# A change to a kernel

A Trainium2 kernel in raw Bass. Each change is traced through the code before it is run; then its result is given, and at the end why.

## The inputs

From the reference program:

~~~python
kernel_name = 'mk_gnn_ffn_d2_gnn_r8_99e1e2'
~~~

The reference program's inputs, by name, type and shape:

~~~text
x: float32 [1250, 512]
src: int32 [20000]
dst: int32 [20000]
L0_gnn_W: float32 [512, 1536]
L0_ffn_gate_w: float32 [512, 8]
L0_ffn_w1: float32 [8, 512, 256]
L0_ffn_w2: float32 [8, 256, 256]
L0_ffn_w3: float32 [8, 256, 512]
L0_ffn_n1: float32 [8, 256]
L0_ffn_n2: float32 [8, 256]
L1_gnn_W: float32 [512, 512]
L1_gnn_b: float32 [512]
L1_gnn_gamma: float32 [512]
L1_gnn_beta: float32 [512]
L1_ffn_w_gating: float32 [512, 6]
L1_ffn_gamma: float32 [512]
L1_ffn_w1: float32 [6, 512, 256]
L1_ffn_w2: float32 [6, 256, 512]
~~~

## The kernel

This version passes the check below. Parts that the changes do not touch are left out, as marked.

~~~python
from contextlib import ExitStack
import concourse.bass as bass
from concourse import mybir
F32 = mybir.dt.float32
BF16 = mybir.dt.bfloat16
I32 = mybir.dt.int32
U32 = mybir.dt.uint32
U16 = mybir.dt.uint16
ALU = mybir.AluOpType
ACT = mybir.ActivationFunctionType
X_AXIS = mybir.AxisListType.X
N, E = 1250, 20000
P, T = 125, 10
D, C = 512, 4
HEADS, DH = 8, 64
EP, ET = 125, 160
HALF = N // 2
# ... lines 18 to 21 left out
NEG = -1.0e30
# ... lines 23 to 25 left out
MT0 = (K0 * N + E0 * (TM - 1)) // TM
E1, H1 = 6, 256
MT1 = (N + E1 * (TM - 1)) // TM
LANES = 3
LN_EPS, RMS_EPS, GATE_EPS = 1e-5, 1e-6, 1e-9
assert E == EP * ET and N == P * T and MT0 % LANES == 0 and MT1 % LANES == 0
# ... lines 32 to 37 stand in the diff
def gnn_moe_kernel(nc, x, src, dst, L0_gnn_W, L0_ffn_gate_w, L0_ffn_w1, L0_ffn_w2, L0_ffn_w3,
                   L0_ffn_n1, L0_ffn_n2, L1_gnn_W, L1_gnn_b, L1_gnn_gamma, L1_gnn_beta,
                   L1_ffn_w_gating, L1_ffn_gamma, L1_ffn_w1, L1_ffn_w2, out):
    counts_d = nc.dram_tensor("counts_d", (N, N), F32).ap()
    logs_d = nc.dram_tensor("logs_d", (N, N), F32).ap()
    slots0_d = nc.dram_tensor("slots0_d", (MT0 * TM, D), F32).ap()
    slots1_d = nc.dram_tensor("slots1_d", (MT1 * TM, D), F32).ap()
    made0_d = nc.dram_tensor("made0_d", (MT0 * TM, D), F32).ap()
    made1_d = nc.dram_tensor("made1_d", (MT1 * TM, D), F32).ap()
    with ExitStack() as ctx:
        def sb(name, shape, dt=F32):
            return ctx.enter_context(nc.sbuf_tensor(name, shape, dt))
        def sem(name):
            return ctx.enter_context(nc.semaphore(name))
        X = sb("X", [P, T, D])
        XN = sb("XN", [P, T, D])
        XT = sb("XT", [128, C, N])
        R_W = sb("R_W", [128, 6144])
        R_B = sb("R_B", [128, 22500])
        R_A = sb("R_A", [128, 7680])
        Wqkv = R_W[:, :].rearrange("p (c n) -> p c n", c=C)
# ... lines 59 to 68 stand in the diff
        iota_dst = R_B[0:EP, 1820:1820 + 64].bitcast(U16)[:, 0:P]
        raw_idx = R_B[0:80, 2000:2500].bitcast(I32).rearrange("p (k e) -> p k e", k=2)
        idx_f = R_B[0:80, 2500:3250].rearrange("p (k e) -> p k e", k=3)
        src_f = R_B[0:80, 3250:3500]
        upper = R_B[0:80, 3500:3750]
        span_diag = R_B[0:80, 3750:4070].rearrange("p (k q) -> p k q", k=4)
        span_tmp = R_B[0:T, 4100:4100 + 5 * ET].rearrange("p (k t) -> p k t", k=5)
        packed = R_A[0:P, 0:HALF].bitcast(I32)
        unpacked = R_A[0:P, 650:650 + N].bitcast(I32)
        CT = R_A[0:P, 1900:1900 + N]
        lnCT = R_A[0:P, 3150:3150 + N]
        penalty = R_A[0:P, 4400:4400 + N]
        stage = R_A[0:P, 5650:5650 + N].rearrange("p (i n) -> p i n", i=T)
        idxT = R_B[0:EP, 6300:6300 + 3 * ET].rearrange("p (k t) -> p k t", k=3)
        win = R_B[0:EP, 6800:6800 + 3 * GEN_WIN].rearrange("p (k t) -> p k t", k=3)
        zero_rows = R_B[:, 7000:7512]
        ln_stage = R_B[0:P, 12500:12500 + N].rearrange("p (i n) -> p i n", i=T)
        sumCT = R_B[0:P, 5000:5000 + N]
        W1E = R_B[:, 0:8192].rearrange("p (e n) -> p e n", e=E0)
        W2E = R_B[:, 8192:12288].rearrange("p (e n) -> p e n", e=E0)
        W3E = R_B[:, 14308:22500].rearrange("p (e n) -> p e n", e=E0)
        N1B = R_W[:, 0:2048]
        N2B = R_W[:, 2048:4096]
        WG = R_W[:, 4096:6144].rearrange("p (c n) -> p c n", c=C)
        def lane(off, n):
            return [R_A[:, 2560 * k + off:2560 * k + off + n] for k in range(LANES)]
# ... lines 95 to 97 left out
        CS_B = XN[:, :, :].rearrange("p i d -> p (i d)")[:, 0:C * N].rearrange("p (i n) -> p i n", i=C)
        CS_C = R_B[0:P, 10000:10000 + (T - 2 * C) * N].rearrange("p (i n) -> p i n", i=T - 2 * C)
        counts_of = [part[:, i, :] for part, n in ((CS_A, C), (CS_B, C), (CS_C, T - 2 * C)) for i in range(n)]
        HS = [R_B[0:P, 12544 + D * i:12544 + D * i + D] for i in range(T)]
        BIAS, GAMMA, BETA = (R_B[:, 6144 + 512 * k:6656 + 512 * k] for k in range(3))
        AGG = [R_A[0:P, 512 * k:512 * k + 512] for k in range(2)]
        AGT = [R_A[:, 1024 + 512 * k:1536 + 512 * k].rearrange("p (c n) -> p c n", c=C) for k in range(2)]
        HG = [R_A[0:P, 2048 + 512 * k:2560 + 512 * k] for k in range(2)]
        XM = [R_W[0:P, D * i:D * i + D] for i in range(8)] + [R_A[0:P, 3072 + D * k:3072 + D * k + D] for k in range(2)]
        W1B = R_B[:, 0:6144].rearrange("p (e n) -> p e n", e=E1)
        GAM1 = R_B[:, 7680:8192]
# ... lines 109 to 118 stand in the diff
        ctl_f = sb("ctl_f", [1, 32])
        ctl = sb("ctl", [1, 32], I32)
        deg_in = sb("deg_in", [P, T])
        deg_part = sb("deg_part", [P, T])
        deg_out = sb("deg_out", [P, T])
        has_edge = sb("has_edge", [P, T])
# ... lines 125 to 133 stand in the diff
        half_pow = sb("half_pow", [128, T])
        before = sb("before", [128, 128])
        ones = sb("ones", [128, 128])
        gate_w = sb("gate_w", [128, C, 8])
        logits = R_A[0:P, 6900:6980].rearrange("p (a b) -> p a b", a=10)
        top = R_A[0:P, 6980:7060].rearrange("p (a b) -> p a b", a=10)
        top_i = R_A[0:P, 7060:7140].bitcast(U32).rearrange("p (a b) -> p a b", a=10)
        pick = R_A[0:P, 7140:7160].rearrange("p (a b) -> p a b", a=10)
        iota8 = sb("iota8", [P, 8])
        iotaT = sb("iotaT", [1, MT0])
        mask = R_A[0:P, 7160:7400].rearrange("p (a b c) -> p a b c", a=3, b=10)
        place = R_A[0:128, 7400:7480].rearrange("p (a b) -> p a b", a=10)
        cnt = sb("cnt", [128, 5, 8])
        cnt_i = sb("cnt_i", [128, 8], I32)
        owner = R_B[0:1, 12288:12288 + 8 * MT0].rearrange("p (t e) -> p t e", e=8)
# ... lines 149 to 153 left out
        sq = [R_B[:, 12544 + H0 * k:12544 + H0 * k + H0] for k in range(LANES)]
        ssum = sb("ssum", [128, LANES])
        rms = sb("rms", [128, LANES])
        ps = ctx.enter_context(nc.psum_tensor("ps", [128, 8 * 512], F32))
        def bank(b, rows=128, cols=512, off=0):
            return ps[0:rows, 512 * b + off:512 * b + off + cols]
        normed = [XN[:, i, :] for i in range(T)]
        names = """x_in edges_in w_in wg_in consts zero_made zeros_out
            idx_step idx_turned span_step diag_made span_sums ctl_sums ctl_ready
            win_made hot slots_free gen_win gen_hot gen_free gen_step
# ... lines 164 to 177 stand in the diff
            out_done pool_chain rows_added degi_made"""
        s = {n: sem(n) for n in names.split()}
        rows_in = [sem(f"rows_in{k}") for k in range(T)]
# ... lines 181 to 187 stand in the diff
        z_in = [s["z_in0"], s["z_in1"], s["z_in2"]]
        yy_out = [s["yy_out0"], s["yy_out1"], s["yy_out2"]]
        @block.sync
        def _(sp):
            sp.dma_start(raw_idx[:, 0, :], dst.rearrange("(q e) -> q e", q=80)).then_inc(S("edges_in"), 16)
            sp.dma_start(raw_idx[:, 1, :], src.rearrange("(q e) -> q e", q=80)).then_inc(S("edges_in"), 16)
            sp.dma_start(X[:, :, :], x.rearrange("(i p) d -> p i d", p=P)).then_inc(S("x_in"), 16)
# ... lines 195 to 197 left out
            for d, n in ((slots0_d, MT0), (slots1_d, MT1)):
                sp.dma_start(d.rearrange("(t p) d -> p t d", p=TM),
                             zero_rows.unsqueeze(1).to_broadcast([TM, n, D])).then_inc(S("zeros_out"), 16)
            def store_counts(b):
                sp.wait_ge(S("ct_moved"), 3 * b + 3)
                sp.dma_start(counts_d[:, bass.ds(b * P, P)].rearrange("(i p) d -> p i d", p=P),
                             stage).then_inc(S("counts_out"), 16)
                sp.wait_ge(S("lnct_moved"), 3 * b + 3)
                sp.dma_start(logs_d[:, bass.ds(b * P, P)].rearrange("(i p) d -> p i d", p=P),
# ... lines 207 to 230 stand in the diff
                             L0_ffn_w1[e].rearrange("(c p) n -> p c n", c=C)).then_inc(S("w1e_in"), 16)
            for n_, dest in ((L0_ffn_n1, N1B), (L0_ffn_n2, N2B)):
                sp.dma_start(dest, n_.rearrange("e h -> (e h)").partition_broadcast(128)).then_inc(S("nrm_in"), 16)
            for e in range(E0):
# ... lines 235 to 237 left out
            def mix_loads(slots, made, groups, ins, turned, outs, moved, meanwhile=None):
                def load(t, k, wait):
                    if wait is not None:
                        sp.wait_ge(turned, wait)
                    sp.dma_start(xs[k][:, :], slots[bass.ds(t * TM, TM), :]).then_inc(ins[k], 16)
                def store(t, k, g):
                    sp.wait_ge(moved, g * LANES + k + 1)
                    sp.dma_start(made[bass.ds(t * TM, TM), :], ys[k][:, :]).then_inc(outs[k], 16)
                for k in range(LANES):
                    load(k, k, None)
                with sp.Fori(0, groups - 1) as g:
# ... lines 249 to 257 left out
            sp.wait_ge(S("counts_out"), 16 * T)
            sp.dma_start(CS_A, counts_d[0:C * P, :].rearrange("(i p) d -> p i d", p=P)).then_inc(S("counts_in"), 16)
# ... lines 260 to 266 left out
            sp.dma_start(CS_C, counts_d[2 * C * P:N, :].rearrange("(i p) d -> p i d", p=P)).then_inc(S("counts_in"), 16)
# ... lines 268 to 283 left out
            for i in range(T):
                sp.wait_ge(S("x_stored"), i + 1)
                sp.dma_start(out[P * i:P * i + P, :], X[:, i, :]).then_inc(S("out_done"), 16)
# ... lines 287 to 289 left out
        def _(pe):
# ... lines 291 to 315 left out
            def count_window(g0, tiles, buf, *sems):
                count_group(g0, buf, *sems, first=True)
                with pe.Fori(1, tiles // GROUP - 1) as k:
                    count_group(g0 + k * GROUP, buf, *sems)
                count_group(g0 + (tiles - GROUP), buf, *sems, last=True)
# ... lines 321 to 380 left out
            for part in (1, 0):
                for j in range(4):
                    for q, (a, z) in enumerate(PIECES):
                        above_zero(pe, S("qk_moved"), n - 3)
                        for c in range(C):
                            w = part * D + j * 128
                            ins = pe.matmul(bank(2 + n % 4, 128, z - a), Wqkv[:, c, w:w + 128], XT[:, c, a:z],
                                            start=c == 0, stop=c == C - 1)
                        ins.then_inc(S("qk_made"), 1)
                        n += 1
            for i in range(T):
                above_zero(pe, S("v_moved"), i - 1)
                for c in range(C):
                    ins = pe.matmul(bank(i % 2, P), XT[:, c, i * P:i * P + P], Wqkv[:, c, 2 * D:3 * D],
                                    start=c == 0, stop=c == C - 1)
# ... lines 396 to 443 stand in the diff
                pe.matmul(bank(3, P, 8 * T), before[0:P, 0:P], m, start=True, stop=True)
                pe.matmul(bank(3, 128, 8 * T, 128), ones[0:P, :], m, start=True, stop=True,
                          skip_group_check=True).then_inc(made, 1)
# ... lines 447 to 453 left out
            def turn_lane(k, bk, source, n, turned, rows_=TM):
                for c in range(n):
                    ins = pe.transpose(bank(bk, 128, rows_, c * rows_), source[:, c * 128:c * 128 + 128],
                                       ident[0:rows_, 0:rows_])
                ins.then_inc(turned, 1)
            def expert_product(k, bk, lhs, weights, e, n, width, made):
                for c in range(n):
                    ins = pe.matmul(bank(bk, TM, width), lhs[:, c * TM:c * TM + TM],
                                    weights.rearrange("p e n -> p (e n)")[:, bass.ds(e * (n * width) + c * width, width)],
# ... lines 463 to 550 left out
        def _(act):
# ... lines 552 to 587 left out
            with act.Else():
                counts_and_logs(0)
                with act.Fori(1, T) as b:
# ... lines 591 to 594 left out
            def move_rows(n0):
                for i in range(T):
                    act.wait_ge(S("xt_turned"), n0 + i + 1)
                    act.activation(XT[:, :, i * P:i * P + P],
                                   bank(i % 2, 128, C * P).rearrange("p (c n) -> p c n", c=C), ACT.Copy)\
# ... lines 600 to 603 left out
            for part in (1, 0):
                for j in range(4):
                    for q, (a, z) in enumerate(PIECES):
                        act.wait_ge(S("qk_made"), n + 1)
# ... lines 608 to 651 stand in the diff
            def mix0(g):
                lanes_ = range(LANES)
                for k in lanes_:
                    act.wait_ge(S("xs_turned"), g * LANES + k + 1)
                    act.activation(xsT[k], bank(2 * k), ACT.Copy).then_inc(S("xs_moved"), 1)
# ... lines 657 to 659 left out
                for k in lanes_:
                    act.wait_ge(S("h1_turned"), g * LANES + k + 1)
                    act.activation(hT[k], bank(2 * k, 128, 256), ACT.Copy).then_inc(S("h1_moved"), 1)
# ... lines 663 to 665 left out
                for k in lanes_:
                    act.wait_ge(S("h2_turned"), g * LANES + k + 1)
                    act.activation(hT[k], bank(2 * k, 128, 256), ACT.Copy).then_inc(S("h2_moved"), 1)
            with act.Fori(0, MT0 // LANES) as g:
                mix0(g)
            for j in range(T):
# ... lines 672 to 676 left out
                if j:
                    act.wait_ge(S("hg_shift"), j)
                    act.activation(HG[1 - b], HG[1 - b], ACT.Gelu).then_inc(S("hg_gelu"), 1)
            act.wait_ge(S("hg_shift"), T)
            act.activation(HG[1], HG[1], ACT.Gelu).then_inc(S("hg_gelu"), 1)
            move_rows(2 * T)
            act.wait_ge(S("g1_step"), 3)
            act.activation(logits[:, :, 0:E1], logits[:, :, 0:E1], ACT.Exp).then_inc(S("g1_exp"), 1)
            def mix1(g):
                lanes_ = range(LANES)
                for k in lanes_:
                    act.wait_ge(S("z_turned"), g * LANES + k + 1)
                    act.activation(xsT[k], bank(2 * k), ACT.Copy).then_inc(S("z_moved"), 1)
# ... lines 690 to 692 left out
                for k in lanes_:
                    act.wait_ge(S("gg_turned"), g * LANES + k + 1)
                    act.activation(hT[k], bank(2 * k, 128, 256), ACT.Copy).then_inc(S("gg_moved"), 1)
# ... lines 696 to 698 left out
        def _(pool):
# ... lines 700 to 705 left out
            pool.memset(ident[:, :], 0.0)
# ... lines 707 to 722 left out
            pool.affine_select(out=ident[:, :], in_=ident[:, :], compare_op=ALU.not_equal, fill=1.0, base=0,
                               pattern=[[-1, 128]], channel_multiplier=1).then_inc(S("consts"), 1)
            def rstd_all(waited, n, eps, made):
                pool.wait_ge(waited, n)
# ... lines 727 to 747 stand in the diff
            pool.wait_ge(S("xn_made"), 2 * T)
            for k in range(K0):
                for i in range(T):
                    pool.indirect_dma_start(slots0_d, bass.IndirectOffsetOnAxis(ap=slot[:, k, i:i + 1], axis=0),
                                            XN[:, i, :], None).then_inc(S("rows_out"), 16)
            pool.wait_ge(S("deg_out_made"), T)
            link(pool.tensor_scalar(inv_in[:, :], deg_in[:, :], 1.0, None, ALU.max))
            link(pool.tensor_scalar(inv_out[:, :], deg_out[:, :], 1.0, None, ALU.max))
# ... lines 756 to 760 left out
            with pool.Fori(0, MT0 // LANES) as g:
# ... lines 762 to 768 left out
            def rstd_tile(waited, n, i, scale, made):
# ... lines 770 to 774 left out
                else:
                    link(pool.tensor_tensor(r, r, half_pow[0:P, 0:1], ALU.pow))
                    pool.tensor_tensor(r, r, scale, ALU.mult).then_inc(made, 1)
# ... lines 778 to 780 left out
                    rstd_tile(S("ln_stat"), 2 * T + n + 1, n, inv_out[:, n:n + 1], S("ln_rstd"))
# ... lines 782 to 786 left out
                rstd_tile(S("ln_stat"), 3 * T + 2 * j + 1, j, None, S("ln_rstd"))
                rstd_tile(S("ln_stat"), 3 * T + 2 * j + 2, j, None, S("ln_rstd"))
# ... lines 789 to 791 left out
                rstd_tile(S("hg_stat"), j + 1, j, None, S("hg_rstd"))
# ... lines 793 to 796 left out
            for i in range(T):
                pool.indirect_dma_start(slots1_d, bass.IndirectOffsetOnAxis(ap=slot[:, 0, i:i + 1], axis=0),
                                        XN[:, i, :], None).then_inc(S("rows1_out"), 16)
# ... lines 800 to 807 left out
        def _(dve):
# ... lines 809 to 835 left out
            least, greatest = bank(7, T, ET), bank(7, T, ET, ET)
# ... lines 837 to 854 left out
            def row_stats(source, i):
                link(dve.bn_stats(stats[0:P, i, :], source[:, i, :]))
                dve.bn_aggr(mv[0:P, i, :], stats[0:P, i, :]).then_inc(S("ln_stat"), 1)
# ... lines 858 to 860 left out
            def layer_norm_rows(n, source, scale=None):
                dve.wait_ge(S("ln_rstd"), n)
                for i in range(T):
                    if scale is None:
                        dve.tensor_scalar(XN[:, i, :], source[:, i, :], mv[0:P, i, 0:1], rstd[0:P, i:i + 1],
                                          ALU.subtract, ALU.mult).then_inc(S("xn_made"), 1)
# ... lines 867 to 881 left out
            def floor_one(b):
                dve.wait_ge(S("ct_made"), b + 1)
                dve.tensor_scalar(lnCT, CT, 1.0, None, ALU.max).then_inc(S("max_made"), 1)
                dve.tensor_scalar(penalty, CT, 0.5, NEG, ALU.is_lt, ALU.mult).then_inc(S("pen_made"), 1)
            def log_counts(b):
                dve.wait_ge(S("ln_made"), b + 1)
                dve.wait_ge(S("pen_made"), b + 1)
                dve.tensor_tensor(lnCT, lnCT, penalty, ALU.add).then_inc(S("lnct_made"), 1)
            def hot_group(g0, w0, hot, free):
                for k in range(GROUP):
                    dve.wait_ge(free, g0 + k + 1)
                    dve.tensor_scalar(oh_dst[:, k, :], iota_dst, win[:, 0, w0 + k:w0 + k + 1], None, ALU.is_equal)
                    dve.tensor_scalar(oh_src[:, k, :], iota_src, win[:, 1, w0 + k:w0 + k + 1],
                                      win[:, 2, w0 + k:w0 + k + 1], ALU.is_equal, ALU.mult).then_inc(hot, 1)
            def make_window(b, start, tiles, made, n):
                off = tile_off[0:EP, bass.ds(b, 1)] if not isinstance(b, int) else tile_off[0:EP, b:b + 1]
                dve.tensor_scalar(win[:, 0, 0:tiles], idxT[:, 0, bass.ds(start, tiles)], off, None, ALU.subtract)
                dve.tensor_copy(win[:, 1:3, 0:tiles], idxT[:, 1:3, bass.ds(start, tiles)]).then_inc(made, 1)
# ... lines 900 to 920 left out
            with dve.Else():
                NW = ET // GEN_WIN
                with dve.Fori(0, T) as b:
                    for w in range(NW):
# ... lines 925 to 934 left out
                        gstep(dve.tensor_copy(packed, ps[0:P, 0:HALF]), 1)
                        gstep(dve.tensor_scalar(unpacked[:, 0:HALF], packed, 2 ** SHIFT - 1, None, ALU.bitwise_and), 2)
                        gstep(dve.tensor_scalar(unpacked[:, HALF:N], packed, SHIFT, None, ALU.logical_shift_right), 3)
                        if w == 0:
                            dve.tensor_copy(sumCT, unpacked).then_inc(S("gen_fold"), 1)
                        else:
                            dve.tensor_tensor(sumCT, sumCT, unpacked, ALU.add).then_inc(S("gen_fold"), 1)
# ... lines 942 to 950 left out
            for i in range(T):
                dve.wait_ge(S("v_turned"), i + 1)
                if i == 0:
# ... lines 954 to 1015 stand in the diff
                    ins = dve.max(top[:, i, :], logits[:, i, :])
                link(ins)
                for i in range(T):
                    ins = dve.max_index(top_i[:, i, :], top[:, i, :], logits[:, i, :])
                link(ins)
            row_stats(X, T - 1)
            layer_norm_rows(2, X)
# ... lines 1023 to 1032 left out
            dve.tensor_tensor(mask[:, 2, :, :], mask[:, 0, :, :], mask[:, 1, :, :], ALU.add)\
# ... lines 1034 to 1068 left out
            def mix0(g):
# ... lines 1070 to 1080 left out
                for k in lanes_:
                    n = g * LANES + k + 1
                    dve.wait_ge(S("rms_made"), n)
                    dve.scalar_tensor_tensor(h1n[k], act1[k], rms[:, k:k + 1], N1B[:, bass.ds(e[k] * H0, H0)],
                                             ALU.mult, ALU.mult).then_inc(S("n1_made"), 1)
# ... lines 1086 to 1093 left out
                for k in lanes_:
                    n = g * LANES + k + 1
                    dve.wait_ge(S("rms2_made"), n)
                    dve.scalar_tensor_tensor(h2n[k], act1[k], rms[:, k:k + 1], N2B[:, bass.ds(e[k] * H0, H0)],
                                             ALU.mult, ALU.mult).then_inc(S("h2_scaled"), 1)
                    dve.wait_ge(S("h2_scaled"), n)
                    dve.tensor_tensor(h2n[k], h2n[k], h1n[k], ALU.add).then_inc(S("n2_made"), 1)
# ... lines 1101 to 1108 left out
            def add_rows(i, n, gate, nth):
                dve.scalar_tensor_tensor(X[:, i, :], rows[n], gate, X[:, i, :],
                                         ALU.mult, ALU.add).then_inc(S("rows_added"), 1)
                dve.wait_ge(S("rows_added"), nth)
            def rows_over_root(i):
                dve.wait_ge(S("ln_rstd"), 2 + i + 1)
                dve.tensor_scalar(HS[i], X[:, i, :], mv[0:P, i, 0:1], rstd[0:P, i:i + 1],
                                  ALU.subtract, ALU.mult).then_inc(S("hs_made"), 1)
# ... lines 1117 to 1126 left out
            def finish(j):
                b = j % 2
                dve.wait_ge(S("hg_made"), j + 1)
                dve.tensor_tensor(HG[b], bank(4 + b, P), BIAS[0:P, :], ALU.add).then_inc(S("hg_biased"), 1)
                dve.wait_ge(S("hg_biased"), j + 1)
                link(dve.bn_stats(stats[0:P, j, :], HG[b]))
                dve.bn_aggr(mv[0:P, j, :], stats[0:P, j, :]).then_inc(S("hg_stat"), 1)
                dve.wait_ge(S("hg_stat"), j + 1)
                dve.wait_ge(S("hg_rstd"), j + 1)
                link(dve.tensor_scalar(HG[b], HG[b], mv[0:P, j, 0:1], rstd[0:P, j:j + 1], ALU.subtract, ALU.mult))
                link(dve.tensor_tensor(HG[b], HG[b], GAMMA[0:P, :], ALU.mult))
                dve.tensor_tensor(HG[b], HG[b], BETA[0:P, :], ALU.add).then_inc(S("hg_shift"), 1)
            def add_layer(j):
                dve.wait_ge(S("hg_gelu"), j + 1)
# ... lines 1141 to 1143 left out
                dve.tensor_scalar(XM[j], X[:, j, :], mv[0:P, j, 0:1], rstd[0:P, j:j + 1],
                                  ALU.subtract, ALU.mult).then_inc(S("xn_made"), 1)
# ... lines 1146 to 1164 left out
            for i in range(T):
                link(dve.tensor_scalar(XN[:, i, :], XM[i], mv[0:P, i, 0:1], rstd[0:P, i:i + 1],
                                       ALU.subtract, ALU.mult))
                dve.tensor_tensor(XN[:, i, :], XN[:, i, :], GAM1[0:P, :], ALU.mult).then_inc(S("xn_made"), 1)
# ... lines 1169 to 1211 left out
def kernel(**inputs):
# ... lines 1213 to 1218 left out
    for name in _INS:
        a = _np.ascontiguousarray(inputs[name])
        arrays[f"in_{name}_dram"] = a
        args.append(nc.dram_tensor(f"in_{name}_dram", a.shape, _mybir.dt.from_np(a.dtype), kind="ExternalInput").ap())
    for i, (shape, dtype) in enumerate(_OUTS):
        dt = _mybir.dt.from_np(_np.dtype(dtype))
        args.append(nc.dram_tensor(f"out_{i}_dram", shape, dt, kind="ExternalOutput").ap())
# ... lines 1226 to 1228 left out
~~~

## The check

Each version is built for the chip and then run in the instruction-level simulator with its race detector on. The run must end, and the outputs must be finite and agree with the reference within bounds. A version can fail by a data race, a semaphore race, a deadlock, NaN or inf, wrong values, a read of memory that it has not written, or a refusal by the build. The simulator fills memory that was never written with NaN and refuses most reads of bytes that still belong to an earlier tile. The race detector takes semaphore waits and drains, with what follows from them, as order. Queue order serves between TensorE's matmuls and transposes, except in the row-tile case below; on another engine it does not order a compute instruction's write after an earlier compute instruction's read, whatever the distance. It also counts as data races, when nothing orders them, two engines on one PSUM bank and 32-partition quadrant, reads included; two matmuls from different row tiles of one tiling mode into one bank and quadrant; and two Pool instructions in which different Q7 cores both read or both write the same 16 partitions, the cores being counted from each operand's start partition. A wait on an engine's compute instruction covers its earlier compute instructions. Most reads of SBUF or PSUM bytes last written under another tensor's name are refused, padding included.

## Change 1, to the kernel above

~~~diff
--- before.py
+++ after.py
@@ -32,6 +32,21 @@
 assert WIN * EP < 2 ** SHIFT and GEN_WIN * EP < 2 ** SHIFT and ET % GEN_WIN == 0
 PIECES = ((0, 512), (512, 1024), (1024, N))
 TPIECES = ((0, 4), (4, 8), (8, 10))
+KPIECES = ((0, 417), (417, 834), (834, N))
+PAIRS = HEADS // 2
+UNITS = T * PAIRS
+BLOCKS = 5
+ACT_BLOCKS, DVE_BLOCKS = (0, 1, 3), (2, 4)
+def turned_ring():
+    order = []
+    for u in range(UNITS + 2):
+        if u >= 2:
+            order.append(("out", u - 2, 0))
+        if u < UNITS:
+            order += [("block", u, b) for b in range(BLOCKS)]
+    return order
+RING = turned_ring()
+RING_AT = {entry: n for n, entry in enumerate(RING)}
 def above_zero(eng, sem, value):
     if not (isinstance(value, int) and value <= 0):
         eng.wait_ge(sem, value)
@@ -59,10 +74,9 @@
         QT = R_B[:, 0:5000].rearrange("p (j n) -> p j n", j=4)
         KT = R_B[:, 5000:10000].rearrange("p (j n) -> p j n", j=4)
         LNB = [R_B[0:P, 10000 + 1250 * b:10000 + 1250 * b + N] for b in range(2)]
-        SC = [R_A[0:P, 1250 * b:1250 * b + N] for b in range(2)]
-        PR = [R_A[0:P, 2500 + 1250 * b:2500 + 1250 * b + N] for b in range(2)]
-        PT = [R_A[0:P, 5000 + 1250 * b:5000 + 1250 * b + N].rearrange("p (j n) -> p j n", j=T)
-              for b in range(2)]
+        SC = [[R_A[0:P, 1250 * (2 * b + h):1250 * (2 * b + h) + N] for h in range(2)] for b in range(2)]
+        PT = [R_W[0:P, 2 * N * b:2 * N * b + 2 * N].rearrange("p (j n) -> p j n", j=2 * T) for b in range(2)]
+        OT = [R_W[:, 4 * N + P * b:4 * N + P * b + P] for b in range(2)]
         oh_src = R_B[0:EP, 0:GROUP * HALF // 2].bitcast(BF16).rearrange("p (g n) -> p g n", g=GROUP)
         oh_dst = R_B[0:EP, 1250:1250 + GROUP * P // 2].bitcast(BF16).rearrange("p (g n) -> p g n", g=GROUP)
         iota_src = R_B[0:EP, 1500:1500 + 314].bitcast(U16)[:, 0:HALF]
@@ -109,10 +123,9 @@
         W2B = R_B[:, 12544:18688].rearrange("p (e n) -> p e n", e=E1)
         rows = [R_A[0:P, D * n:D * n + D] if n < 12 else R_B[0:P, D * (n - 12):D * (n - 12) + D]
                 for n in range(K0 * T)]
-        count_rows = [R_W[0:P, 640 + N * k:640 + N * k + N] for k in range(4)]
+        count_rows = [R_B[0:P, 14308 + N * k:14308 + N * k + N] for k in range(5)]
         ident = sb("ident", [128, 128])
         zeros_b = sb("zeros_b", [1, 640], BF16)
-        Qst = R_W[:, 0:4 * P].rearrange("p (j n) -> p j n", j=4)
         tile_off = sb("tile_off", [128, T])
         bounds = sb("bounds", [80, 4])
         spans = sb("spans", [T, 8])
@@ -125,9 +138,8 @@
         inv_in = sb("inv_in", [P, T])
         inv_out = sb("inv_out", [P, T])
         neg_max = sb("neg_max", [P, 4])
-        den = sb("den", [P, 2])
-        rden = sb("rden", [P, 2])
-        head_out = R_W[0:P, 512:640].rearrange("p (b n) -> p b n", b=2)
+        den = sb("den", [P, 4])
+        rden = sb("rden", [P, 4])
         stats = sb("stats", [128, T, 6])
         mv = sb("mv", [128, T, 2])
         rstd = sb("rstd", [128, T])
@@ -164,14 +176,14 @@
             packed_out unpacked_out ct_made max_made pen_made ln_made lnct_made
             ct_turned lnct_turned ct_moved lnct_moved counts_out
             dve_chain ln_stat ln_rstd xn_made xt_turned xt_moved v_turned v_moved
-            qk_made qk_moved q_staged s_made z_made p_made p_turned pt_moved_a pt_moved_v o_made o_moved
+            qk_made qk_moved s_made z_made p_made p_turned pt_moved_a pt_moved_v o_made ot_moved ot_turned
             rden_made x_added x_stored
             gate_in w1e_in w2e_in w3e_in nrm_in log_made mask_made rank_made gen_fold
             slot_made gate_step gate_exp rows_out xs_in0 xs_in1 xs_in2 xs_turned xs_moved h1_made g1_made
             ss_made rms_step rms_made n1_made h1_turned h1_moved h2_made g2_made ss2_made rms2_step
             rms2_made h2_scaled n2_made h2_turned h2_moved y_made y_moved y_out0 y_out1 y_out2
             counts_in logs_out vec_in hs_made agg_made agg_moved agg_turned agt_moved hg_made hg_biased
-            hg_stat hg_rstd hg_pow hg_shift hg_gelu
+            hg_stat hg_rstd hg_shift hg_gelu
             gate1_in w1b_in w2b_in gam_in log1_made g1_step g1_exp rank1_made deg_out_made
             log1_top slot1_made rows1_out z_in0 z_in1 z_in2 z_turned z_moved hh_made gg_made gg_turned
             gg_moved yy_made yy_moved yy_out0 yy_out1 yy_out2
@@ -181,7 +193,7 @@
         def S(n):
             return s[n]
         block = ctx.enter_context(nc.Block())
-        count_rows_in = [sem(f"count_rows_in{k}") for k in range(4)]
+        count_rows_in = [sem(f"count_rows_in{k}") for k in range(5)]
         logs_in = [sem("logs_in0"), sem("logs_in1")]
         xs_in = [s["xs_in0"], s["xs_in1"], s["xs_in2"]]
         y_out = [s["y_out0"], s["y_out1"], s["y_out2"]]
@@ -207,24 +219,26 @@
                              ln_stage).then_inc(S("logs_out"), 16)
             with sp.Fori(0, T) as b:
                 store_counts(b)
-            def load_logs(i, b, guard):
-                if guard:
-                    sp.wait_ge(S("z_made"), i * HEADS - HEADS)
-                sp.dma_start(LNB[b], logs_d[bass.ds(i * P, P), :]).then_inc(logs_in[b], 16)
+            def load_logs(i):
+                if i > 1:
+                    sp.wait_ge(S("z_made"), 6 * PAIRS * (i - 1))
+                sp.dma_start(LNB[i % 2], logs_d[i * P:i * P + P, :]).then_inc(logs_in[i % 2], 16)
             sp.wait_ge(S("logs_out"), 16 * T)
-            load_logs(0, 0, False)
-            load_logs(1, 1, False)
-            sp.wait_ge(S("qk_made"), 24)
-            sp.wait_ge(S("v_turned"), T)
+            load_logs(0)
+            load_logs(1)
+            sp.wait_ge(S("counts_out"), 16 * T)
             for i in range(T):
-                above_zero(sp, S("deg_out_made"), i - 3)
-                sp.dma_start(count_rows[i % 4], counts_d[i * P:i * P + P, :]).then_inc(count_rows_in[i % 4], 16)
+                if i > 4:
+                    sp.wait_ge(S("deg_out_made"), i - 4)
+                sp.dma_start(count_rows[i % 5], counts_d[i * P:i * P + P, :]).then_inc(count_rows_in[i % 5], 16)
+            load_logs(2)
+            load_logs(3)
+            sp.wait_ge(S("deg_out_made"), T)
             for e in range(E0):
                 sp.dma_start(W3E[:, e, :].rearrange("p (c n) -> p c n", c=2),
                              L0_ffn_w3[e].rearrange("(c p) n -> p c n", c=2)).then_inc(S("w3e_in"), 16)
-            with sp.Fori(1, T // 2) as ii:
-                load_logs(2 * ii, 0, True)
-                load_logs(2 * ii + 1, 1, True)
+            for i in range(4, T):
+                load_logs(i)
             sp.wait_ge(S("x_added"), T * HEADS)
             for e in range(E0):
                 sp.dma_start(W1E[:, e, :].rearrange("p (c n) -> p c n", c=C),
@@ -396,48 +410,62 @@
                 ins.then_inc(S("v_turned"), 1)
             pe.wait_ge(S("v_moved"), T)
             pe.wait_ge(S("qk_moved"), 24)
-            def scores(u, h, buf, j_staged, pieces=(0, 1, 2)):
-                r = DH * (h % 2)
-                if pieces[0] == 0:
-                    pe.wait_ge(S("q_staged"), j_staged)
-                    above_zero(pe, S("z_made"), u - 1)
-                for q in pieces:
-                    a, z = PIECES[q]
-                    ins = pe.matmul(bank(3 * buf + q, P, z - a), Qst[r:r + DH, h // 2, :],
-                                    KT[r:r + DH, h // 2, a:z], start=True, stop=True)
-                if pieces[-1] == 2:
-                    ins.then_inc(S("s_made"), 1)
-            def head(u, i, h, more, guard):
-                buf = h % 2
-                pe.wait_ge(S("p_made"), u + 1)
-                for q, (a, z) in enumerate(TPIECES):
-                    if q == 0 and guard:
-                        pe.wait_ge(S("pt_moved_a"), 2 * u)
-                    if q == 1 and guard:
-                        pe.wait_ge(S("o_moved"), u)
-                    if q == 2:
-                        pe.wait_ge(S("pt_moved_a"), 2 * u + 1)
-                    for jj in range(a, z):
-                        ins = pe.transpose(bank(6 + q % 2, P, P, (jj - a) * P), PR[buf][:, jj * P:jj * P + P],
+            def release_ring(n):
+                if n < 0:
+                    return
+                kind, u, b = RING[n]
+                if kind == "out":
+                    pe.wait_ge(S("x_added"), 2 * u + 2)
+                elif b in ACT_BLOCKS:
+                    pe.wait_ge(S("pt_moved_a"), 3 * u + ACT_BLOCKS.index(b) + 1)
+                else:
+                    pe.wait_ge(S("pt_moved_v"), 2 * u + DVE_BLOCKS.index(b) + 1)
+            def scores(u):
+                i, j = u // PAIRS, u % PAIRS
+                for t, (a, z) in enumerate(KPIECES):
+                    g = 3 * u + t
+                    for h in range(2):
+                        r = DH * h
+                        above_zero(pe, S("z_made"), 2 * (g - 2) + h + 1 if g > 1 else 0)
+                        pe.matmul(bank(2 * h + g % 2, P, z - a), QT[r:r + DH, j, i * P:i * P + P],
+                                  KT[r:r + DH, j, a:z], start=True, stop=True).then_inc(S("s_made"), 1)
+            def turn_weights(u):
+                for b in range(BLOCKS):
+                    n = RING_AT["block", u, b]
+                    pe.wait_ge(S("p_made"), 2 * u + 2)
+                    release_ring(n - 3)
+                    for k in range(4):
+                        kt, h = 2 * b + k // 2, k % 2
+                        ins = pe.transpose(bank(4 + n % 3, P, P, k * P), SC[u % 2][h][:, kt * P:kt * P + P],
                                            ident[0:P, 0:P])
                     ins.then_inc(S("p_turned"), 1)
-                    if more and q != 1:
-                        scores(u + 2, (h + 2) % HEADS, buf, i * 4 + (h + 2) // 2 + 1, (0,) if q == 0 else (1, 2))
-                pe.wait_ge(S("pt_moved_a"), 2 * u + 2)
-                pe.wait_ge(S("pt_moved_v"), u + 1)
-                for jj in range(T):
-                    ins = pe.matmul(bank(7, P, DH), PT[buf][:, jj, :],
-                                    XN[:, jj, h * DH:h * DH + DH], start=jj == 0, stop=jj == T - 1)
+            def weigh_values(u):
+                j = u % PAIRS
+                above_zero(pe, S("ot_moved"), u)
+                for kt in range(T):
+                    if kt % 2 == 0:
+                        release_ring(RING_AT["block", u, kt // 2])
+                    for h in range(2):
+                        r = DH * h
+                        ins = pe.matmul(ps[r:r + DH, 512 * 7:512 * 7 + P],
+                                        XN[:, kt, (2 * j + h) * DH:(2 * j + h) * DH + DH], PT[u % 2][:, 2 * kt + h, :],
+                                        start=kt == 0, stop=kt == T - 1)
                 ins.then_inc(S("o_made"), 1)
-            scores(0, 0, 0, 1)
-            scores(1, 1, 1, 1)
-            for h in range(HEADS):
-                head(h, 0, h, True, h > 0)
-            with pe.Fori(1, T - 1) as i:
-                for h in range(HEADS):
-                    head(i * HEADS + h, i, h, True, True)
-            for h in range(HEADS):
-                head((T - 1) * HEADS + h, T - 1, h, h < 6, True)
+            def turn_output(u):
+                n = RING_AT["out", u, 0]
+                pe.wait_ge(S("ot_moved"), u + 1)
+                release_ring(n - 3)
+                pe.transpose(bank(4 + n % 3, P, 128), OT[u % 2], ident[:, :]).then_inc(S("ot_turned"), 1)
+            scores(0)
+            for u in range(UNITS + 2):
+                if u + 1 < UNITS:
+                    scores(u + 1)
+                if u >= 2:
+                    turn_output(u - 2)
+                if u < UNITS:
+                    turn_weights(u)
+                if 1 <= u <= UNITS:
+                    weigh_values(u - 1)
             pe.wait_ge(S("x_added"), T * HEADS)
             def rank(mask_sem, mask_v, m, made):
                 pe.wait_ge(mask_sem, mask_v)
@@ -608,44 +636,32 @@
                         act.activation((KT if part else QT)[:, j, a:z], bank(2 + n % 4, 128, z - a), ACT.Copy,
                                        scale=1.0 if part else DH ** -0.5).then_inc(S("qk_moved"), 1)
                         n += 1
-            def exponential(u, h, guard):
-                buf = h % 2
-                act.wait_ge(S("z_made"), u + 1)
-                if guard:
-                    act.wait_ge(S("p_turned"), 3 * u - 3)
-                act.activation(PR[buf], SC[buf], ACT.Exp, bias=neg_max[:, h % 4:h % 4 + 1], scale=-1.0,
-                               accum_out=den[:, buf:buf + 1]).then_inc(S("p_made"), 1)
-            def move_turned(u, h):
-                buf = h % 2
-                for q in (0, 2):
-                    a, z = TPIECES[q]
-                    act.wait_ge(S("p_turned"), 3 * u + q + 1)
-                    if q == 0:
-                        above_zero(act, S("o_made"), u - 1)
-                    act.activation(PT[buf][:, a:z, :],
-                                   bank(6 + q % 2, P, (z - a) * P).rearrange("p (i n) -> p i n", n=P), ACT.Copy)\
-                       .then_inc(S("pt_moved_a"), 1)
-            def move_output(u, h):
+            def exponential(u, h):
+                act.wait_ge(S("z_made"), 6 * u + 5 + h)
+                act.activation(SC[u % 2][h], SC[u % 2][h], ACT.Exp, bias=neg_max[:, 2 * (u % 2) + h:2 * (u % 2) + h + 1],
+                               scale=-1.0, accum_out=den[:, 2 * (u % 2) + h:2 * (u % 2) + h + 1])\
+                   .then_inc(S("p_made"), 1)
+            def move_block(u, b):
+                act.wait_ge(S("p_turned"), BLOCKS * u + b + 1)
+                above_zero(act, S("o_made"), u - 1)
+                act.activation(PT[u % 2][:, 4 * b:4 * b + 4, :],
+                               bank(4 + RING_AT["block", u, b] % 3, P, 4 * P).rearrange("p (i n) -> p i n", n=P),
+                               ACT.Copy).then_inc(S("pt_moved_a"), 1)
+            def move_output(u):
                 act.wait_ge(S("o_made"), u + 1)
-                act.wait_ge(S("rden_made"), 2 * u + 2)
-                above_zero(act, S("x_added"), u - 1)
-                act.activation(head_out[:, h % 2, :], bank(7, P, DH), ACT.Copy, scale=rden[:, h % 2:h % 2 + 1])\
-                   .then_inc(S("o_moved"), 1)
-            exponential(0, 0, False)
-            for h in range(HEADS):
-                move_turned(h, h)
-                exponential(h + 1, h + 1, h >= 1)
-                move_output(h, h)
-            with act.Fori(1, T - 1) as i:
-                for h in range(HEADS):
-                    move_turned(i * HEADS + h, h)
-                    exponential(i * HEADS + h + 1, h + 1, True)
-                    move_output(i * HEADS + h, h)
-            for h in range(HEADS):
-                move_turned((T - 1) * HEADS + h, h)
-                if h < HEADS - 1:
-                    exponential((T - 1) * HEADS + h + 1, h + 1, True)
-                move_output((T - 1) * HEADS + h, h)
+                above_zero(act, S("ot_turned"), u - 1)
+                act.activation(OT[u % 2], bank(7, 128, P), ACT.Copy).then_inc(S("ot_moved"), 1)
+            exponential(0, 0)
+            exponential(0, 1)
+            for u in range(UNITS + 1):
+                if u < UNITS:
+                    for b in ACT_BLOCKS:
+                        move_block(u, b)
+                if u + 1 < UNITS:
+                    exponential(u + 1, 0)
+                    exponential(u + 1, 1)
+                if u >= 1:
+                    move_output(u - 1)
             move_rows(T)
             act.wait_ge(S("gate_step"), 1)
             act.activation(gates[:, 0, :], gates[:, 0, :], ACT.Exp).then_inc(S("gate_exp"), 1)
@@ -727,21 +743,6 @@
                 link(pool.tensor_scalar(rstd[0:P, :], mv[0:P, :, 1], 1.0, eps, ALU.mult, ALU.add))
                 pool.tensor_tensor(rstd[0:P, :], rstd[0:P, :], half_pow[0:P, :], ALU.pow).then_inc(made, 1)
             rstd_all(S("ln_stat"), T, LN_EPS, S("ln_rstd"))
-            pool.wait_ge(S("qk_moved"), 24)
-            for j in range(4):
-                pool.tensor_copy(Qst[:, j, :], QT[:, j, 0:P]).then_inc(S("q_staged"), 1)
-            def add_heads(i, stage_next):
-                for h in range(HEADS):
-                    if stage_next and h % 2 == 0:
-                        j = h // 2
-                        pool.wait_ge(S("s_made"), i * HEADS + h + 2)
-                        pool.tensor_copy(Qst[:, j, :], QT[:, j, bass.ds(i * P + P, P)]).then_inc(S("q_staged"), 1)
-                    xa = X[:, :, :].rearrange("p i d -> p (i d)")[:, bass.ds(i * D + h * DH, DH)]
-                    pool.wait_ge(S("o_moved"), i * HEADS + h + 1)
-                    pool.tensor_tensor(xa, xa, head_out[:, h % 2, :], ALU.add).then_inc(S("x_added"), 1)
-            with pool.Fori(0, T - 1) as i:
-                add_heads(i, True)
-            add_heads(T - 1, False)
             rstd_all(S("ln_stat"), 2 * T, LN_EPS, S("ln_rstd"))
             pool.wait_ge(S("slot_made"), 1)
             pool.wait_ge(S("zeros_out"), 32)
@@ -954,62 +955,74 @@
                     dve.wait_ge(S("xt_turned"), T)
                 dve.tensor_copy(XN[:, i, :], bank(i % 2, P)).then_inc(S("v_moved"), 1)
             dve.wait_ge(S("lnct_moved"), 3 * T)
-            def await_scores(u, tb, nth_logs, h):
-                if h == 0:
-                    dve.wait_ge(logs_in[tb], nth_logs)
-                dve.wait_ge(S("s_made"), u + 1)
-                above_zero(dve, S("p_made"), u - 1)
-            def negate_scores(tb, h):
-                buf = h % 2
-                dve.tensor_tensor_reduce(SC[buf], ps[0:P, 1536 * buf:1536 * buf + N], LNB[tb],
-                                         -1.0, 3.0e38, ALU.add, ALU.min, neg_max[:, h % 4:h % 4 + 1]).then_inc(S("z_made"), 1)
-            def move_turned(u, h):
-                buf = h % 2
-                a, z = TPIECES[1]
-                dve.wait_ge(S("p_turned"), 3 * u + 2)
+            def negate_scores(u, t):
+                i, j = u // PAIRS, u % PAIRS
+                a, z = KPIECES[t]
+                g = 3 * u + t
+                if t == 0:
+                    if j == 0:
+                        dve.wait_ge(logs_in[i % 2], 16 * (i // 2) + 16)
+                    above_zero(dve, S("p_turned"), BLOCKS * (u - 1))
+                for h in range(2):
+                    dve.wait_ge(S("s_made"), 2 * g + h + 1)
+                    least = neg_max[:, 2 * (u % 2) + h:2 * (u % 2) + h + 1]
+                    if t:
+                        dve.wait_ge(S("z_made"), 2 * (g - 1) + h + 1)
+                    dve.tensor_tensor_reduce(SC[u % 2][h][:, a:z], bank(2 * h + g % 2, P, z - a), LNB[i % 2][:, a:z],
+                                             -1.0, least if t else 3.0e38, ALU.add, ALU.min, least)\
+                       .then_inc(S("z_made"), 1)
+            def move_block(u, b):
+                dve.wait_ge(S("p_turned"), BLOCKS * u + b + 1)
                 above_zero(dve, S("o_made"), u - 1)
-                dve.tensor_copy(PT[buf][:, a:z, :], bank(7, P, (z - a) * P).rearrange("p (i n) -> p i n", n=P))\
+                dve.tensor_copy(PT[u % 2][:, 4 * b:4 * b + 4, :],
+                                bank(4 + RING_AT["block", u, b] % 3, P, 4 * P).rearrange("p (i n) -> p i n", n=P))\
                    .then_inc(S("pt_moved_v"), 1)
-            def inverse_den(u, i, h):
-                buf = h % 2
-                dve.wait_ge(S("p_made"), u + 1)
-                above_zero(dve, S("o_moved"), u - 1)
-                dve.reciprocal(rden[:, buf:buf + 1], den[:, buf:buf + 1]).then_inc(S("rden_made"), 1)
+            def inverse_den(u):
+                two = slice(2 * (u % 2), 2 * (u % 2) + 2)
+                dve.wait_ge(S("p_made"), 2 * u + 2)
+                above_zero(dve, S("x_added"), 2 * (u - 1))
+                dve.reciprocal(rden[:, two], den[:, two]).then_inc(S("rden_made"), 1)
                 dve.wait_ge(S("rden_made"), 2 * u + 1)
-                dve.scalar_tensor_tensor(rden[:, buf:buf + 1], neg_max[:, h % 4:h % 4 + 1], -0.1 * NEG,
-                                         rden[:, buf:buf + 1], ALU.is_lt, ALU.mult).then_inc(S("rden_made"), 1)
+                dve.scalar_tensor_tensor(rden[:, two], neg_max[:, two], -0.1 * NEG, rden[:, two],
+                                         ALU.is_lt, ALU.mult).then_inc(S("rden_made"), 1)
+            def add_output(u):
+                i, j = u // PAIRS, u % PAIRS
+                n = RING_AT["out", u, 0]
+                dve.wait_ge(S("ot_turned"), u + 1)
+                dve.wait_ge(S("rden_made"), 2 * u + 2)
+                for h in range(2):
+                    xa = X[:, i, (2 * j + h) * DH:(2 * j + h) * DH + DH]
+                    dve.scalar_tensor_tensor(xa, bank(4 + n % 3, P, DH, h * DH),
+                                             rden[:, 2 * (u % 2) + h:2 * (u % 2) + h + 1], xa,
+                                             ALU.mult, ALU.add).then_inc(S("x_added"), 1)
             def out_degree(i):
-                dve.wait_ge(count_rows_in[i % 4], 16 * (i // 4) + 16)
-                dve.tensor_reduce(deg_out[:, i:i + 1], count_rows[i % 4], X_AXIS, ALU.add)\
+                dve.wait_ge(count_rows_in[i % 5], 16 * (i // 5) + 16)
+                dve.tensor_reduce(deg_out[:, i:i + 1], count_rows[i % 5], X_AXIS, ALU.add)\
                    .then_inc(S("deg_out_made"), 1)
-            def attend(i, tb, nth_logs, last=False, norm=(), degrees=()):
-                for h in range(HEADS):
-                    u = i * HEADS + h
-                    more = not (last and h >= HEADS - 2)
-                    nxt = (tb, nth_logs, h + 2) if h < HEADS - 2 else (1 - tb, nth_logs + 16 * tb, h + 2 - HEADS)
-                    move_turned(u, h)
-                    if more:
-                        await_scores(u + 2, *nxt)
-                    inverse_den(u, i, h)
-                    if more:
-                        negate_scores(nxt[0], nxt[2])
-                    if h < len(degrees):
-                        out_degree(degrees[h])
-                    if h < len(norm):
-                        dve.wait_ge(S("x_added"), (norm[h] + 1) * HEADS)
-                        row_stats(X, norm[h])
             dve.wait_ge(S("counts_out"), 16 * T)
-            await_scores(0, 0, 16, 0)
-            negate_scores(0, 0)
-            await_scores(1, 0, 16, 1)
-            negate_scores(0, 1)
-            attend(0, 0, 16, degrees=range(5))
-            attend(1, 1, 16, degrees=range(5, T))
-            with dve.Fori(1, T // 2 - 1) as ii:
-                attend(2 * ii, 0, 16 * ii + 16)
-                attend(2 * ii + 1, 1, 16 * ii + 16)
-            attend(T - 2, 0, 8 * T, norm=range(T - 2))
-            attend(T - 1, 1, 8 * T, last=True, norm=(T - 2,))
+            for t in range(3):
+                negate_scores(0, t)
+            for u in range(UNITS + 2):
+                if u + 1 < UNITS:
+                    negate_scores(u + 1, 0)
+                if u >= 2:
+                    add_output(u - 2)
+                if u < UNITS:
+                    inverse_den(u)
+                if u + 1 < UNITS:
+                    negate_scores(u + 1, 1)
+                if u < UNITS:
+                    move_block(u, DVE_BLOCKS[0])
+                if u + 1 < UNITS:
+                    negate_scores(u + 1, 2)
+                if u < UNITS:
+                    move_block(u, DVE_BLOCKS[1])
+                if u < T:
+                    out_degree(u)
+                elif u % PAIRS == 2:
+                    for i in (range(u // PAIRS) if u == T + PAIRS else (u // PAIRS - 1,)):
+                        dve.wait_ge(S("x_added"), (i + 1) * HEADS)
+                        row_stats(X, i)
             dve.wait_ge(S("x_added"), T * HEADS)
             def two_best():
                 for i in range(T):
~~~

### Trace

1. Diff in order, no judgement.
- Constants: KPIECES, PAIRS=4, UNITS=40, the ring order of PSUM banks 4 to 6.
- Buffers: SC becomes four R_A views (columns 0 to 5000); PT and OT go into R_W (0 to 5250); `count_rows` becomes five R_B views from 14308; Qst, PR and `head_out` go; den and rden widen to 4.
- Semaphores: q_staged, o_moved and hg_pow go; ot_moved and ot_turned come; `count_rows_in` gets five.
- sync: logs and count rows are reordered and unrolled.
- PE: scores to banks 0 to 3, weight transposes to 4 to 6, outputs to bank 7 by column half, output transposes in the ring.
- ACT: exp in place, block and output moves.
- Pool: Q staging and the additions into X go.
- DVE: scores negated piecewise, blocks, denominators, additions into X, degrees, row statistics.

2. Space. PT ends at 5000, OT at 4·1250+2·125=5250, inside 6144. SC ends at 5000 of 7680. Count rows end at 14308+6250=20558 of 22500; W3E shares those bytes, and its load follows `sp.wait_ge(S("deg_out_made"), T)`. PT covers Wqkv, but the first PT write follows p_turned, a PE increment behind the last projection matmul. These fit.

3. Score banks. For g=3u+t, bank is `2 * h + g % 2`: head 0 uses 0 and 1, head 1 uses 2 and 3, so the two row tiles (rows 0-63 and 64-127) never share a bank. Reuse waits for z_made 2(g-2)+h+1, which is the increment of (g-2, h). s_made rises 2g+1, 2g+2; the Trainium skill states that matmuls complete in program order. Closed.

4. Piecewise minimum. For t=1 and 2, `dve.wait_ge(S("z_made"), 2 * (g - 1) + h + 1)` precedes the read of `least`. The result is the minimum of negated scores, and exp waits for 6u+5+h, the t=2 increment of that head. SC[u%2] is rewritten only after p_turned 5(u-1), covering unit u-2's transposes. Could neg_max of unit u be overwritten while inverse_den(u) still reads it? negate_scores(u+1,2) waits for z_made of (u+1,1), issued after inverse_den(u), and that wait covers it before negate_scores(u+2,0). Closed. The pointer as initial value is a new operand form; the Trainium skill allows [P,1] scalars on VectorE.

5. Ring. From unit 2 on, the order is out(u-2), b0..b4. Entry minus 3: out needs b2 of u-1, b0 needs b3, b1 needs b4, b2 needs out(u-2), b3 needs b0, b4 needs b1. Release counts are 3u+index+1 on ACT, 2u+index+1 on DVE, and x_added 2u+2. Each entry has one reading engine, so with these release waits and the readers' own waits for `p_turned` and `ot_turned` no two engines meet in a bank. Issue order on PE, `turn_output(u - 2)` then `turn_weights(u)`, matches.

6. Bank 7. Each head's group writes 64 partitions, quadrants 0-1 or 2-3, so per the Trainium skill the `start` of one does not clear the other's bits. ACT waits o_made u+1; the next unit waits ot_moved u+1. OT parity is guarded by ot_turned u-1. The transpose takes [128,125] to [125,128], with the whole of OT written.

7. Deadlock. At DVE trip u, negate(u+1,0) needs scores(u+1), which PE issues before turning unit u; its third piece needs only negate(u+1,0). add_output(u-2) precedes inverse_den(u), so x_added 2(u-1) is reached. PE's b2 of u waits for add_output(u-2), which precedes move_block(u,2). ACT issues exponential(u+1) before move_output(u-1), which precedes turn_output(u-1) on PE. No cycle.

8. sync. Row 5 waits deg_out_made 1, row 9 waits 5, reached at DVE trip 4. load_logs(2) waits z_made 24, units 0 to 3 done, and is needed at trip 7. load_logs(3) waits 48. The 24 per row is 4 units of 6 increments. W3E waits 10 degrees, reached at trip 9. Closed.

9. x_added totals 40·2=80=T·HEADS, so the final waits hold. Adding from PSUM uses one PSUM input per instruction, legal on VectorE.

10. Row statistics. The lines are `elif u % PAIRS == 2:` and `for i in (range(u // PAIRS) if u == T + PAIRS else (u // PAIRS - 1,)):`. Which rows come out? u=2 and u=6 go to out_degree. u=10: 10 is not below T, 10%4=2, and T+PAIRS=14, so the else gives row 10//4-1=1; its wait x_added 16 is met by add_output(7). u=14: range(3) gives rows 0, 1, 2. u=18, 22, 26, 30, 34, 38 give 3 to 8. Row 1 appears twice: ten calls inside the loop, where rows 0 to 8 need nine.

11. Does the extra increment matter? row_stats does `.then_inc(S("ln_stat"), 1)`. ln_stat enters at T=10, as `rstd_all(S("ln_stat"), T, ...)` requires. Values after the loop's trips: 11 at u=10, 14 at u=14, then 15, 16, 17, 18, 19, and 20 at u=38. The last row's `row_stats(X, T - 1)` comes later and makes 21. Pool has `rstd_all(S("ln_stat"), 2 * T, LN_EPS, S("ln_rstd"))`, so its wait for 20 passes after row 8, before row 9's statistics.

12. What Pool then touches: `pool.tensor_scalar(rstd[0:P, :], mv[0:P, :, 1], ...)` reads all ten rows of mv. DVE's `dve.bn_aggr(mv[0:P, i, :], ...)` with i=9 writes mv[:,9,:]. Could a DVE wait put that write after Pool's read? The first wait on Pool's result is `dve.wait_ge(S("ln_rstd"), n)` in `layer_norm_rows(2, X)`, after row_stats(X, T-1). In the other direction, wait 20 covers only row 8. With the additions removed from Pool, nothing else there waits for later DVE work between the two rstd_all calls. The accesses are unordered on two engines. Pool would moreover usually take row 9's variance from the first normalization, a finite wrong scale. The later waits counted from 2T are also one ahead.

13. Forecast. Scores, ring and output paths appear closed; hg_pow's use in left-out lines cannot be judged. The duplicate of row 1 lets Pool read mv while DVE writes row 9, with no order on any schedule, so the race detector should report first, ahead of the wrong values.

Verdict before the run: it fails with a data race (chance of passing: 4 in 100).

### Result

The version failed with a data race.

~~~text
RaceCondition: Single-core race (core 0)
WRITE(mv) without proper synchronization with prior op READ(mv) which is Pool instruction #22, but this WRITE is only synchronized with Pool instructions through #21.
Prior Instruction I-6993 :  PL TensorScalarPtr wait:S[ln_stat]>=20 out=[dt.float32@rstd_set:[[10, 125], [1, 10]]] in=[dt.float32@mv_set+1:[[20, 125], [2, 10]], 1, 0.00001] op0=AluOpType.mult reverse0=False op1=AluOpType.add reverse1=False apply_transpose=False is_tensor_scalar_addr=False is_scalar_tensor_tensor=False is_tensor_tensor_scan=False negate_second_output=False  update:S[pool_chain]++1
Current Instruction I-10167 : DVE BNStatsAggregate wait:S[dve_chain]>=26 out=[dt.float32@mv_set+18:[[20, 125], [1, 2]]] in=[dt.float32@stats_set+54:[[60, 125], [1, 6]]]  update:S[ln_stat]++1
~~~

## Trying a fix

Steps 10 to 12 found it. Pool's `ln_stat` wait for 20, whose read of `mv` is #22, passes one increment early; DVE, ordered only through Pool's #21, writes `mv_set+18`, row 9. The catch-up must come at trip T, so each row counts once.

~~~diff
--- before.py
+++ after.py
@@ -1021,5 +1021,5 @@
                     out_degree(u)
                 elif u % PAIRS == 2:
-                    for i in (range(u // PAIRS) if u == T + PAIRS else (u // PAIRS - 1,)):
+                    for i in (range(u // PAIRS) if u == T else (u // PAIRS - 1,)):
                         dve.wait_ge(S("x_added"), (i + 1) * HEADS)
                         row_stats(X, i)
~~~

Trip 10 now gives rows 0 and 1, trip 14 row 2, and trips 18 to 38 rows 3 to 8. `ln_stat` stands at 19 after the loop and row 9 makes 20, so Pool reads `mv` after every write. Row 1 needs `x_added` 16, met by `add_output(7)`. No space or semaphore changes. The remaining risk is a later fault in left-out lines, or in the expert phase, which the first stop hid. Chance of passing: 87 in 100.

The patched version passed the check.

The run confirms that the race is gone and that no later fault shows in the check; it was not run on a chip. The patch cures the fault by correcting the count, and gives up no part of the change. "must come at trip T" is too strong: dropping trip 10 and leaving `range(3)` at trip 14 also counts each row once. "after every write" holds only up to row 9, since `finish` writes `mv` later.

## Why change 1 failed

A wait for at least a count proves only the increments it counted and what is ordered before them. Pool's wait for 20 has to count row 9's increment, but the second increment for row 1 comes earlier on DVE and takes its place, and row 9's write is ordered neither after the wait nor before it. That follows from the code and the message. Before the change, `norm=range(T - 2)` and `norm=(T - 2,)` named each of the nine rows once.

A chip could be harmed too: the Trainium skill says engines synchronise only through semaphores, so Pool can take row 9's old variance (not run).

The trace in hindsight. The forecast was right, and steps 10 to 12 decided it. Step 13 left the removed `hg_pow` open because any use of it would be in left-out lines; the patched version passes without touching that name, so that doubt is settled for the build and simulator. The same pass leaves the score banks, ring, bank 7 and load order of steps 3 to 8 without objection there. Wrong values, which step 12 named as a further effect, were not run separately; the repair removes their cause.

To carry over. When a change moves increments into a loop with conditions, list every trip that reaches the increment and compare the total with each later wait on that semaphore, especially a trip just before a special-cased one.
